# A change to a kernel

A Trainium2 kernel in Tile. Each change is traced through the code before it is run; then its result is given, and at the end why.

## The inputs

From the reference program:

~~~python
kernel_name = 'mk_prb_d4_jaxref_r8_3b6b15'
~~~

The reference program's inputs, by name, type and shape:

~~~text
L0_attn_x: float32 [4, 1024, 128]
L0_attn_Wk: float32 [128, 128]
L0_attn_Wv: float32 [128, 128]
L0_attn_Wq: float32 [128, 128]
L0_attn_Wout: float32 [128, 128]
L0_attn_W0: float32 [128, 128]
L0_attn_W1: float32 [128, 128]
L0_attn_Wg_decay: float32 [1, 128]
L0_attn_bg_decay: float32 [1]
L0_attn_Wg_lr: float32 [1, 128]
L0_attn_bg_lr: float32 [1]
L0_attn_Wg_mom: float32 [1, 128]
L0_attn_bg_mom: float32 [1]
L0_ffn_w12: float32 [8, 512, 128]
L0_ffn_w3: float32 [8, 128, 256]
L0_ffn_gate_w: float32 [8, 128]
L1_attn_Wq: float32 [128, 128]
L1_attn_bq: float32 [128]
L1_attn_Wk: float32 [128, 128]
L1_attn_bk: float32 [128]
L1_attn_Wv: float32 [128, 128]
L1_attn_bv: float32 [128]
L1_attn_Wo: float32 [128, 128]
L1_attn_bo: float32 [128]
L1_ffn_w_gate: int32 [384, 128]
L1_ffn_w_up: int32 [384, 128]
L1_ffn_w_down: int32 [128, 384]
L2_attn_ln_g: float32 [128]
L2_attn_ln_b: float32 [128]
L2_attn_mix_w: float32 [128, 1, 3]
L2_attn_mix_b: float32 [128]
L2_attn_Wi: float32 [128, 128]
L2_attn_bi: float32 [128]
L2_attn_Wsin: float32 [128, 32]
L2_attn_bsin: float32 [32]
L2_attn_Wd: float32 [128, 32]
L2_attn_bd: float32 [32]
L2_attn_Wsel: float32 [128, 32]
L2_attn_bsel: float32 [32]
L2_attn_Wso: float32 [32, 128]
L2_attn_bso: float32 [128]
L2_attn_Wg: float32 [128, 128]
L2_attn_bg: float32 [128]
L2_attn_Wout: float32 [128, 128]
L2_attn_bout: float32 [128]
L2_ffn_w_gate: int32 [384, 128]
L2_ffn_w_up: int32 [384, 128]
L2_ffn_w_down: int32 [128, 384]
L3_attn_pos_phases: float32 [2048, 128]
L3_attn_Wpv: float32 [128, 128]
L3_attn_bpv: float32 [128]
L3_attn_Wk: float32 [128, 128]
L3_attn_bk: float32 [128]
L3_attn_Wkv: float32 [128, 128]
L3_attn_bkv: float32 [128]
L3_attn_Wg1: float32 [256, 128]
L3_attn_bg1: float32 [128]
L3_attn_Wg2: float32 [128, 1]
L3_attn_bg2: float32 [1]
L3_attn_Wb1: float32 [128, 64]
L3_attn_bb1: float32 [64]
L3_attn_Wb2: float32 [64, 2]
L3_attn_bb2: float32 [2]
L3_attn_ln_g: float32 [128]
L3_attn_ln_b: float32 [128]
L3_attn_Wo: float32 [128, 128]
L3_attn_bo: float32 [128]
L3_ffn_w_gate: float32 [352, 128]
L3_ffn_w_up: float32 [352, 128]
L3_ffn_w_down: float32 [128, 352]
~~~

## The kernel

This version passes the check below.

~~~python
import math
from contextlib import ExitStack
import concourse.bass as bass
import concourse.tile as tile
from concourse import mybir
from concourse.masks import make_identity, make_upper_triangular
from concourse._compat import with_exitstack
F32 = mybir.dt.float32
I32 = mybir.dt.int32
AF = mybir.ActivationFunctionType
ALU = mybir.AluOpType
AX = mybir.AxisListType
P = 128
D = 128
B = 4
L = 1024
NT = L // P
NTT = B * NT
TB = 512
NBLK = B * L // TB
E = 8
HM = 256
HID = 384
NHC = HID // P
SD = 32
I3 = 352
W3P = 88
QB = 16
LN_EPS = 1e-5
GRAD_SCALE = 2.0 / 512.0
ERR_CLIP = 5.0
DEQ = 1.0 / 127.0
RSQRT_D = 1.0 / math.sqrt(D)
PI = math.pi
SIN_MAX = 3.1415925
ROUND_MAGIC = 12582912.0
C1 = 6.28125
C2 = 0.00193500518798828125
C3 = 2.0 * PI - C1 - C2
TWO_PI_HI = 6.2831854820251465
TWO_PI_LO = 2.0 * PI - TWO_PI_HI
W0_COLS = [("Wk", 128), ("WkT", 128), ("W0T", 128), ("WvT", 128), ("W1", 128), ("W1T", 128),
           ("Wq", 128), ("WoutT", 128), ("WgT", 3), ("gate_wT", E)]
W1_COLS = [("WqT", 128), ("WkvT", 256), ("WoT", 128), ("bq", 1)]
W2_COLS = [("Wi", 128), ("Wg", 128), ("Wout", 128), ("Wsin", SD), ("Wd", SD), ("Wsel", SD),
           ("Wso", 128), ("ln_g", 1), ("ln_b", 1), ("mix_w", 3), ("mix_b", 1), ("bi", 1),
           ("bg", 1), ("bso", 1), ("bsin", 1), ("bd", 1), ("bsel", 1)]
W3_COLS = [("Wpv", 128), ("Wkv", 128), ("Wk", 128), ("Wg1a", 128), ("Wg1b", 128), ("Wb1", 64),
           ("Wo", 128), ("Wg2", 1), ("Wb2", 2), ("bg1", 1), ("bb1", 1), ("ln_g", 1), ("ln_b", 1)]
ROW_COLS = [("bg0", 3), ("bkv1", 256), ("bo1", 128), ("bout2", 128), ("bpvkv3", 256),
            ("bk3", 128), ("bo3", 128), ("bg23", 1), ("bb23", 2)]
def _width(cols):
    return sum(n for _, n in cols)
def _cut(t, cols):
    out, at = {}, 0
    for name, n in cols:
        out[name] = t[:, at : at + n]
        at += n
    return out
@with_exitstack
def decoder4_kernel(
    ctx: ExitStack,
    tc: tile.TileContext,
    x_in: bass.AP,
    w0: bass.AP,
    w12T: bass.AP,
    w3T: bass.AP,
    w1: bass.AP,
    wgu1: bass.AP,
    wd1: bass.AP,
    w2: bass.AP,
    wgu2: bass.AP,
    wd2: bass.AP,
    w3: bass.AP,
    phases: bass.AP,
    wgate3: bass.AP,
    wup3: bass.AP,
    wdown3: bass.AP,
    rows: bass.AP,
    out: bass.AP,
):
    nc = tc.nc
    V, S, G, T = nc.vector, nc.scalar, nc.gpsimd, nc.tensor
    const = ctx.enter_context(tc.tile_pool(name="const", bufs=1))
    state = ctx.enter_context(tc.tile_pool(name="state", bufs=1))
    small = ctx.enter_context(tc.tile_pool(name="small", bufs=2))
    psum = ctx.enter_context(tc.tile_pool(name="psum", bufs=6, space=bass.MemoryType.PSUM))
    psacc = ctx.enter_context(tc.tile_pool(name="psacc", bufs=2, space=bass.MemoryType.PSUM))
    n_ps = [0]
    def ps(name="ps"):
        n_ps[0] += 1
        return psum.tile([P, 512], F32, tag="ps", name=f"{name}_{n_ps[0]}")
    x = []
    for b in range(B):
        xb = state.tile([P, NT, D], F32, tag=f"x{b}", name=f"x{b}")
        nc.sync.dma_start(out=xb, in_=x_in[b].rearrange("(j p) d -> p j d", p=P))
        x.append(xb)
    l0 = ExitStack()
    l0w = l0.enter_context(tc.tile_pool(name="l0w", bufs=1))
    l0p = l0.enter_context(tc.tile_pool(name="l0p", bufs=2))
    w0_sb = l0w.tile([P, _width(W0_COLS)], F32, tag="w0", name="w0_sb")
    G.dma_start(out=w0_sb, in_=w0)
    W0 = _cut(w0_sb, W0_COLS)
    rows_sb = const.tile([P, _width(ROW_COLS)], F32, tag="rows", name="rows_sb")
    G.dma_start(out=rows_sb, in_=rows.partition_broadcast(P))
    R = _cut(rows_sb, ROW_COLS)
    w12_sb = l0w.tile([P, E, 2 * HM], F32, tag="w12", name="w12_sb")
    nc.sync.dma_start(out=w12_sb.rearrange("p e h -> p (e h)"), in_=w12T)
    w3e_sb = l0w.tile([P, E, 2, D], F32, tag="w3e", name="w3e_sb")
    nc.sync.dma_start(out=w3e_sb.rearrange("p e c d -> p (e c d)"), in_=w3T)
    ident = const.tile([P, P], F32, tag="ident", name="ident")
    make_identity(nc, ident)
    ones = const.tile([P, P], F32, tag="ones", name="ones")
    G.memset(ones, 1.0)
    tri = const.tile([P, P], F32, tag="tri", name="tri")
    make_upper_triangular(nc, tri, val=1.0, diag=True)
    tri_s = const.tile([P, P], F32, tag="tri_s", name="tri_s")
    make_upper_triangular(nc, tri_s, val=1.0, diag=False)
    eps_c = const.tile([P, 1], F32, tag="eps", name="eps_c")
    G.memset(eps_c, LN_EPS)
    hpi_c = const.tile([P, 1], F32, tag="hpi", name="hpi_c")
    G.memset(hpi_c, PI / 2.0)
    w1_sb = const.tile([P, _width(W1_COLS)], F32, tag="w1", name="w1_sb")
    G.dma_start(out=w1_sb, in_=w1)
    W1 = _cut(w1_sb, W1_COLS)
    w2_sb = const.tile([P, _width(W2_COLS)], F32, tag="w2", name="w2_sb")
    G.dma_start(out=w2_sb, in_=w2)
    W2 = _cut(w2_sb, W2_COLS)
    w3_sb = const.tile([P, _width(W3_COLS)], F32, tag="w3", name="w3_sb")
    G.dma_start(out=w3_sb, in_=w3)
    W3 = _cut(w3_sb, W3_COLS)
    ffn_i, ffn_w = [], []
    for i, (gu, dn) in enumerate(((wgu1, wd1), (wgu2, wd2))):
        gui = l0w.tile([P, 2 * HID], I32, tag=f"gui{i}", name=f"gui{i}")
        nc.sync.dma_start(out=gui, in_=gu)
        dni = l0w.tile([P, NHC * D], I32, tag=f"dni{i}", name=f"dni{i}")
        nc.sync.dma_start(out=dni, in_=dn)
        ffn_i.append((gui, dni))
    xn = [state.tile([P, NT, D], F32, tag=f"xn{b}", name=f"xn{b}") for b in range(B)]
    xnT = [state.tile([P, L + 2], F32, tag=f"xnT{b}", name=f"xnT{b}") for b in range(B)]
    for b in range(B):
        G.memset(xnT[b][:, 0:1], 0.0)
        G.memset(xnT[b][:, L + 1 : L + 2], 0.0)
    def blk(t, i):
        c = 1 + (i % 2) * TB
        return t[i // 2][:, c : c + TB]
    def layernorm(src, dst):
        st = small.tile([P, NT, 6], F32, tag="ln_st", name="ln_st")
        mv = small.tile([P, NT, 2], F32, tag="ln_mv", name="ln_mv")
        for j in range(NT):
            V.bn_stats(st[:, j, :], src[:, j, :])
        for j in range(NT):
            V.bn_aggr(mv[:, j, :], st[:, j, :])
        rstd = small.tile([P, NT], F32, tag="ln_rstd", name="ln_rstd")
        S.activation(rstd, mv[:, :, 1], AF.Sqrt, bias=eps_c)
        V.reciprocal(rstd, rstd)
        for j in range(NT):
            V.tensor_scalar(
                dst[:, j, :], src[:, j, :], mv[:, j, 0:1], rstd[:, j : j + 1],
                ALU.subtract, ALU.mult,
            )
    def to_features(src, dst, g=None, bias=None):
        for h in range(2):
            pt = ps("pt")
            for j in range(4):
                T.transpose(pt[:, j * P : (j + 1) * P], src[:, 4 * h + j, :], ident)
            cols = dst[:, 1 + h * TB : 1 + (h + 1) * TB]
            if g is None:
                S.copy(cols, pt)
            else:
                S.activation(cols, pt, AF.Identity, bias=bias, scale=g)
    def mm(o, lhsT, rhs, start=True, stop=True):
        T.matmul(o, lhsT, rhs, start=start, stop=stop)
    def prologue():
        for b in range(B):
            layernorm(x[b], xn[b])
        for b in range(B):
            to_features(xn[b], xnT[b])
    def add_psum(i, p):
        h = (i % 2) * 4
        xv = x[i // 2][:, h : h + 4, :].rearrange("p j d -> p (j d)")
        V.tensor_tensor(xv, p, xv, ALU.add)
    def add_row(b, row, also=None):
        if also is not None:
            G.tensor_tensor(x[b], x[b], also, ALU.add)
        G.tensor_tensor(x[b], x[b], row.unsqueeze(1).to_broadcast([P, NT, D]), ALU.add)
    def ffn(guf, dnf, pool):
        for i in range(NBLK):
            xT = blk(xnT, i)
            hid = pool.tile([P, NHC, TB], F32, tag="ffn_hid", name="ffn_hid")
            for c in range(NHC):
                pg, pu = ps("pg"), ps("pu")
                mm(pg, guf[:, 0, c, :], xT)
                mm(pu, guf[:, 1, c, :], xT)
                sg = pool.tile([P, TB], F32, tag="ffn_sg", name="ffn_sg")
                S.activation(sg, pg, AF.Silu)
                V.tensor_tensor(hid[:, c, :], sg, pu, ALU.mult)
            po = ps("po")
            for j in range(4):
                for c in range(NHC):
                    mm(po[:, j * D : (j + 1) * D], hid[:, c, j * P : (j + 1) * P], dnf[:, c, :],
                       c == 0, c == NHC - 1)
            add_psum(i, po)
    def fp4(pool, dst, src, np_, n, tag):
        s3 = src.rearrange("p (n k) -> p n k", k=QB)
        d3 = dst.rearrange("p (n k) -> p n k", k=QB)
        def bc(t):
            return t[:np_, :].unsqueeze(2).to_broadcast([np_, n, QB])
        sc_ = pool.tile([P, n], F32, tag=f"{tag}_sc", name=f"{tag}_sc")
        V.tensor_reduce(sc_[:np_, :], s3, AX.X, ALU.max, apply_absolute_value=True)
        V.tensor_scalar(sc_[:np_, :], sc_[:np_, :], 1.0 / 6.0, 1e-12, ALU.mult, ALU.max)
        rs = pool.tile([P, n], F32, tag=f"{tag}_rs", name=f"{tag}_rs")
        V.reciprocal(rs[:np_, :], sc_[:np_, :])
        V.tensor_scalar(sc_[:np_, :], sc_[:np_, :], 0.5, None, ALU.mult)
        v_ = pool.tile([P, n * QB], F32, tag=f"{tag}_v", name=f"{tag}_v", bufs=1)
        v = v_[:np_, :]
        V.tensor_tensor(v.rearrange("p (n k) -> p n k", k=QB), s3, bc(rs), ALU.mult)
        S.activation(v, v, AF.Abs)
        sg_ = pool.tile([P, n * QB], F32, tag=f"{tag}_sg", name=f"{tag}_sg", bufs=1)
        sg = sg_[:np_, :]
        S.activation(sg, src, AF.Sign)
        c_ = pool.tile([P, n * QB], F32, tag=f"{tag}_c", name=f"{tag}_c", bufs=1)
        c = c_[:np_, :]
        V.tensor_scalar(c, v, 5.0, 2.0, ALU.is_gt, ALU.mult)
        V.scalar_tensor_tensor(c, v, 3.5, c, ALU.is_gt, ALU.add)
        V.scalar_tensor_tensor(c, v, 2.5, c, ALU.is_gt, ALU.add)
        V.tensor_scalar(c, c, 2.0, None, ALU.mult)
        for mid in (1.75, 1.25, 0.75, 0.25):
            V.scalar_tensor_tensor(c, v, mid, c, ALU.is_gt, ALU.add)
        V.tensor_tensor(c.rearrange("p (n k) -> p n k", k=QB),
                        c.rearrange("p (n k) -> p n k", k=QB), bc(sc_), ALU.mult)
        G.tensor_tensor(d3, c.rearrange("p (n k) -> p n k", k=QB),
                        sg.rearrange("p (n k) -> p n k", k=QB), ALU.mult)
    prologue()
    psc = ps("psc")
    for t in range(NTT):
        b, j = divmod(t, NT)
        mm(psc[:, t * E : (t + 1) * E], xnT[b][:, 1 + j * P : 1 + (j + 1) * P], W0["gate_wT"])
    NS = NTT * E
    def l0t(tag, n=NS):
        return l0w.tile([P, n], F32, tag=tag, name=tag)
    def by_e(t):
        return t.rearrange("p (t e) -> p t e", e=E)
    def over_e(t):
        return t.unsqueeze(2).to_broadcast([P, NTT, E])
    rank = l0w.tile([P, E], F32, tag="rank", name="rank")
    for e in range(E):
        G.memset(rank[:, e : e + 1], float(E - e))
    sc = l0t("sc")
    V.tensor_copy(sc, psc[:, :NS])
    best, hot = [], []
    for n in range(2):
        m = l0t(f"m{n}", NTT)
        V.tensor_reduce(m, by_e(sc), AX.X, ALU.max)
        w = l0t("w")
        V.tensor_tensor(by_e(w), by_e(sc), over_e(m), ALU.is_equal)
        V.tensor_tensor(by_e(w), by_e(w), rank.unsqueeze(1).to_broadcast([P, NTT, E]), ALU.mult)
        k = l0t("k", NTT)
        V.tensor_reduce(k, by_e(w), AX.X, ALU.max)
        oh = l0t(f"oh{n}")
        V.tensor_tensor(by_e(oh), by_e(w), over_e(k), ALU.is_equal)
        if n == 0:
            V.scalar_tensor_tensor(sc, oh, -3.0e38, sc, ALU.mult, ALU.add)
        best.append(m)
        hot.append(oh)
    e2 = l0t("e2", NTT)
    V.tensor_tensor(e2, best[1], best[0], ALU.subtract)
    S.activation(e2, e2, AF.Exp)
    p1 = l0t("p1", NTT)
    V.tensor_scalar(p1, e2, 1.0, None, ALU.add)
    V.reciprocal(p1, p1)
    p2 = l0t("p2", NTT)
    V.tensor_tensor(p2, e2, p1, ALU.mult)
    probs = l0t("probs")
    V.tensor_tensor(by_e(hot[0]), by_e(hot[0]), over_e(p1), ALU.mult)
    V.tensor_tensor(by_e(hot[1]), by_e(hot[1]), over_e(p2), ALU.mult)
    V.tensor_tensor(probs, hot[0], hot[1], ALU.add)
    tok_sum = l0w.tile([P, B], F32, tag="tok_sum", name="tok_sum")
    for b in range(B):
        V.tensor_reduce(tok_sum[:, b : b + 1], xnT[b][:, 1 : L + 1], AX.X, ALU.add)
    mean_c = l0w.tile([P, 1], F32, tag="mean_c", name="mean_c")
    V.tensor_reduce(mean_c, tok_sum, AX.X, ALU.add)
    mean_b = l0w.tile([P, P], F32, tag="mean_b", name="mean_b")
    V.tensor_scalar(mean_b, ones, mean_c, 1.0 / (B * L), ALU.mult, ALU.mult)
    pgt = ps("pgt")
    mm(pgt[:, 0:3], mean_b, W0["WgT"])
    gates = l0w.tile([P, 3], F32, tag="gates", name="gates")
    V.tensor_tensor(gates, pgt[:, 0:3], R["bg0"], ALU.add)
    S.activation(gates, gates, AF.Tanh, scale=0.5)
    V.tensor_scalar(gates, gates, 0.5, 0.5, ALU.mult, ALU.add)
    keep = l0w.tile([P, 1], F32, tag="keep", name="keep")
    V.tensor_scalar(keep, gates[:, 0:1], -1.0, 1.0, ALU.mult, ALU.add)
    nlr = l0w.tile([P, 1], F32, tag="nlr", name="nlr")
    V.tensor_scalar(nlr, gates[:, 1:2], -1.0, None, ALU.mult)
    mom0 = l0w.tile([P, 1], F32, tag="mom0", name="mom0")
    V.tensor_scalar(mom0, gates[:, 2:3], 0.0, None, ALU.mult)
    nWvT = l0w.tile([P, P], F32, tag="nWvT", name="nWvT")
    V.tensor_scalar(nWvT, W0["WvT"], -1.0, None, ALU.mult)
    pk = ps("pk")
    mm(pk[:, :P], W0["Wk"], W0["W0T"])
    WkW0 = l0w.tile([P, P], F32, tag="WkW0", name="WkW0")
    V.tensor_copy(WkW0, pk[:, :P])
    g1_ps = psacc.tile([P, 512], F32, tag="acc", name="g1_ps")
    g0_ps = psacc.tile([P, 512], F32, tag="acc", name="g0_ps")
    for i in range(NBLK):
        xT = blk(xnT, i)
        pp = ps("pp")
        mm(pp, WkW0, xT)
        s = l0p.tile([P, TB], F32, tag="s", name="s")
        S.activation(s, pp, AF.Tanh, scale=0.5)
        V.tensor_scalar(s, s, 0.5, 0.5, ALU.mult, ALU.add)
        a1 = l0p.tile([P, TB], F32, tag="a1", name="a1")
        V.tensor_tensor(a1, s, pp, ALU.mult)
        pe = ps("pe")
        mm(pe, nWvT, xT, True, False)
        mm(pe, W0["W1T"], a1, False, True)
        er = l0p.tile([P, TB], F32, tag="er", name="er")
        V.tensor_scalar(er, pe, ERR_CLIP, -ERR_CLIP, ALU.min, ALU.max)
        pd = ps("pd")
        mm(pd, W0["W1"], er)
        sp = l0p.tile([P, TB], F32, tag="sp", name="sp")
        V.scalar_tensor_tensor(sp, s, 1.0, a1, ALU.subtract, ALU.mult)
        G.tensor_tensor(sp, s, sp, ALU.subtract)
        d1 = l0p.tile([P, TB], F32, tag="d1", name="d1")
        V.tensor_tensor(d1, sp, pd, ALU.mult)
        tok = {}
        for nm, src in (("a1", a1), ("er", er), ("d1", d1)):
            pt = ps("ptk")
            for j in range(4):
                T.transpose(pt[:, j * P : (j + 1) * P], src[:, j * P : (j + 1) * P], ident)
            tt = l0p.tile([P, 4, P], F32, tag=f"{nm}_tok", name=f"{nm}_tok")
            S.copy(tt.rearrange("p j d -> p (j d)"), pt)
            tok[nm] = tt
        for j in range(4):
            first, last = i == 0 and j == 0, i == NBLK - 1 and j == 3
            mm(g1_ps[:, :P], tok["er"][:, j, :], tok["a1"][:, j, :], first, last)
            mm(g0_ps[:, :P], xn[i // 2][:, (i % 2) * 4 + j, :], tok["d1"][:, j, :], first, last)
    def stepped(w, g_ps, name):
        c = l0w.tile([P, P], F32, tag=f"{name}_c", name=f"{name}_c")
        V.tensor_scalar(c, g_ps, GRAD_SCALE, 1.0, ALU.mult, ALU.min)
        V.tensor_scalar(c, c, -1.0, None, ALU.max)
        V.tensor_scalar(c, c, nlr, mom0, ALU.mult, ALU.add)
        n = l0w.tile([P, P], F32, tag=name, name=name)
        V.scalar_tensor_tensor(n, w, keep, c, ALU.mult, ALU.add)
        return n
    W1n = stepped(W0["W1"], g1_ps[:, :P], "W1n")
    g0x = l0w.tile([P, P], F32, tag="g0x", name="g0x")
    V.tensor_copy(g0x, g0_ps[:, :P])
    pg0 = ps("pg0")
    mm(pg0[:, :P], W0["WkT"], g0x)
    W0nT = stepped(W0["W0T"], pg0[:, :P], "W0nT")
    pn = ps("pn")
    mm(pn[:, :P], W0["Wq"], W0nT)
    WqW0n = l0w.tile([P, P], F32, tag="WqW0n", name="WqW0n")
    V.tensor_copy(WqW0n, pn[:, :P])
    pm = ps("pm")
    mm(pm[:, :P], W1n, W0["WoutT"])
    W1nWo = l0w.tile([P, P], F32, tag="W1nWo", name="W1nWo")
    V.tensor_copy(W1nWo, pm[:, :P])
    for i, (gui, dni) in enumerate(ffn_i):
        guf = const.tile([P, 2, NHC, P], F32, tag=f"guf{i}", name=f"guf{i}")
        V.tensor_scalar(guf.rearrange("p a c h -> p (a c h)"), gui, DEQ, None, ALU.mult)
        dnf = const.tile([P, NHC, D], F32, tag=f"dnf{i}", name=f"dnf{i}")
        V.tensor_scalar(dnf.rearrange("p c d -> p (c d)"), dni, DEQ, None, ALU.mult)
        ffn_w.append((guf, dnf))
    chunks = [(0, 128), (128, 128), (256, 96)]
    PCS = const.tile([P, NT, 2, D], F32, tag="PCS", name="PCS")
    wq_T = const.tile([P, 2, I3], F32, tag="wq_T", name="wq_T")
    wd_T = const.tile([P, 3, D], F32, tag="wd_T", name="wd_T")
    with tc.tile_pool(name="prep", bufs=1) as prep:
        ph = prep.tile([P, NT, D], F32, tag="ph", name="ph")
        nc.sync.dma_start(out=ph, in_=phases.rearrange("(j p) d -> p j d", p=P))
        kr = prep.tile([P, NT, D], F32, tag="kr", name="kr")
        for consts in ((C1, C2, C3), (TWO_PI_HI, TWO_PI_LO)):
            V.tensor_scalar(kr, ph, 1.0 / (2.0 * PI), ROUND_MAGIC, ALU.mult, ALU.add)
            V.tensor_scalar(kr, kr, -ROUND_MAGIC, None, ALU.add)
            for cst in consts:
                V.scalar_tensor_tensor(ph, kr, -cst, ph, ALU.mult, ALU.add)
        V.tensor_scalar(ph, ph, SIN_MAX, -SIN_MAX, ALU.min, ALU.max)
        S.activation(PCS[:, :, 1, :], ph, AF.Sin)
        S.activation(ph, ph, AF.Abs)
        S.activation(PCS[:, :, 0, :], ph, AF.Sin, bias=hpi_c, scale=-1.0)
        for a, src in enumerate((wgate3, wup3)):
            wn = prep.tile([W3P, 4, D], F32, tag="wn", name="wn")
            nc.sync.dma_start(out=wn, in_=src.rearrange("(c p) d -> p c d", p=W3P))
            wn2 = wn.rearrange("p c d -> p (c d)")
            fp4(prep, wn2, wn2, W3P, 4 * D // QB, "qw")
            pt = ps("ptw")
            for c in range(4):
                T.transpose(pt[:, c * W3P : (c + 1) * W3P], wn[:, c, :], ident[:W3P, :W3P])
            S.copy(wq_T[:, a, :], pt[:, :I3])
        wdn = prep.tile([P, I3], F32, tag="wdn", name="wdn")
        nc.sync.dma_start(out=wdn, in_=wdown3)
        fp4(prep, wdn, wdn, P, I3 // QB, "qd")
        pt = ps("ptd")
        for c, (o, n) in enumerate(chunks):
            T.transpose(pt[:n, c * P : c * P + P], wdn[:, o : o + n], ident)
        for c, (o, n) in enumerate(chunks):
            S.copy(wd_T[:n, c, :], pt[:n, c * P : c * P + P])
    for i in range(NBLK):
        xT = blk(xnT, i)
        for e in range(E):
            hid = l0p.tile([P, 2, TB], F32, tag="moe_hid", name="moe_hid")
            for c in range(2):
                ph1, ph2 = ps("ph1"), ps("ph2")
                mm(ph1, w12_sb[:, e, c * P : (c + 1) * P], xT)
                mm(ph2, w12_sb[:, e, HM + c * P : HM + (c + 1) * P], xT)
                sg = l0p.tile([P, TB], F32, tag="moe_sg", name="moe_sg")
                S.activation(sg, ph1, AF.Silu)
                V.tensor_tensor(hid[:, c, :], sg, ph2, ALU.mult)
            po = ps("pmoe")
            for j in range(4):
                for c in range(2):
                    mm(po[:, j * D : (j + 1) * D], hid[:, c, j * P : (j + 1) * P],
                       w3e_sb[:, e, c, :], c == 0, c == 1)
            for j in range(4):
                t = 4 * i + j
                xv = x[i // 2][:, (i % 2) * 4 + j, :]
                V.scalar_tensor_tensor(
                    xv, po[:, j * D : (j + 1) * D], probs[:, t * E + e : t * E + e + 1], xv,
                    ALU.mult, ALU.add,
                )
        pq = ps("pq")
        mm(pq, WqW0n, xT)
        hq = l0p.tile([P, TB], F32, tag="hq", name="hq")
        S.activation(hq, pq, AF.Silu)
        pr = ps("pr")
        for j in range(4):
            mm(pr[:, j * D : (j + 1) * D], hq[:, j * P : (j + 1) * P], W1nWo)
        add_psum(i, pr)
    l0.close()
    l12 = ExitStack()
    big = l12.enter_context(tc.tile_pool(name="big", bufs=4))
    with tc.tile_pool(name="l1p", bufs=2) as l1p:
        prologue()
        for b in range(B):
            add_row(b, R["bo1"])
        for b in range(B):
            QT = big.tile([P, L + 2], F32, tag="b2", name="QT")
            for h in range(2):
                pq = ps("pq1")
                mm(pq, W1["WqT"], blk(xnT, 2 * b + h))
                z = l1p.tile([P, TB], F32, tag="qz", name="qz")
                S.activation(z, pq, AF.Identity, bias=W1["bq"])
                t = l1p.tile([P, TB], F32, tag="qt", name="qt")
                V.tensor_scalar(t, z, 0.0, None, ALU.min)
                S.activation(t, t, AF.Exp)
                V.scalar_tensor_tensor(QT[:, h * TB : (h + 1) * TB], z, 0.0, t, ALU.max, ALU.add)
            kv_ps = psacc.tile([P, 512], F32, tag="acc", name="kv_ps")
            ks_ps = psacc.tile([P, 512], F32, tag="acc", name="ks_ps")
            for jj in range(NT // 2):
                pkv = ps("pkv")
                for u in range(2):
                    j = 2 * jj + u
                    mm(pkv[:, u * 256 : (u + 1) * 256], xnT[b][:, 1 + j * P : 1 + (j + 1) * P],
                       W1["WkvT"])
                kv = l1p.tile([P, 2, 256], F32, tag="kv", name="kv")
                V.tensor_tensor(
                    kv, pkv.rearrange("p (u c) -> p u c", u=2),
                    R["bkv1"].unsqueeze(1).to_broadcast([P, 2, 256]), ALU.add,
                )
                kt = l1p.tile([P, 2, D], F32, tag="kt", name="kt")
                V.tensor_scalar(kt, kv[:, :, 0:D], 0.0, None, ALU.min)
                S.activation(kt, kt, AF.Exp)
                kk = l1p.tile([P, 2, D], F32, tag="kk", name="kk")
                V.scalar_tensor_tensor(kk, kv[:, :, 0:D], 0.0, kt, ALU.max, ALU.add)
                for u in range(2):
                    first, last = jj == 0 and u == 0, jj == NT // 2 - 1 and u == 1
                    mm(kv_ps[:, :D], kv[:, u, D:256], kk[:, u, :], first, last)
                    mm(ks_ps[:, 0:1], kk[:, u, :], ones[:, 0:1], first, last)
            kvT = l1p.tile([P, D], F32, tag="kvT", name="kvT")
            V.tensor_copy(kvT, kv_ps[:, :D])
            po = ps("pkvo")
            mm(po[:, :D], kvT, W1["WoT"])
            aug = l1p.tile([P, D + 1], F32, tag="aug", name="aug")
            V.tensor_copy(aug[:, :D], po[:, :D])
            V.tensor_scalar(aug[:, D : D + 1], ks_ps[:, 0:1], 1e-6, None, ALU.add)
            for j in range(NT):
                pc = ps("pc")
                mm(pc[:, : D + 1], QT[:, j * P : (j + 1) * P], aug)
                rz = l1p.tile([P, 1], F32, tag="rz", name="rz")
                V.reciprocal(rz, pc[:, D : D + 1])
                V.scalar_tensor_tensor(
                    x[b][:, j, :], pc[:, :D], rz, x[b][:, j, :], ALU.mult, ALU.add
                )
        ffn(*ffn_w[0], l1p)
    with tc.tile_pool(name="l2p", bufs=2) as l2p, tc.tile_pool(name="l2s", bufs=1) as l2s:
        prologue()
        hT, mixT = [], []
        for b in range(B):
            hn = l2p.tile([P, NT, D], F32, tag="hn", name="hn")
            layernorm(xn[b], hn)
            add_row(b, R["bout2"], xn[b])
            h = big.tile([P, L + 2], F32, tag="b1", name="hT")
            G.memset(h[:, 0:1], 0.0)
            G.memset(h[:, L + 1 : L + 2], 0.0)
            to_features(hn, h, g=W2["ln_g"], bias=W2["ln_b"])
            mx = big.tile([P, L + 2], F32, tag="b2", name="mixT")
            mv = mx[:, 1 : L + 1]
            V.tensor_scalar(mv, h[:, 1 : L + 1], W2["mix_w"][:, 1:2], W2["mix_b"],
                            ALU.mult, ALU.add)
            V.scalar_tensor_tensor(mv, h[:, 0:L], W2["mix_w"][:, 0:1], mv, ALU.mult, ALU.add)
            V.scalar_tensor_tensor(mv, h[:, 2 : L + 2], W2["mix_w"][:, 2:3], mv,
                                   ALU.mult, ALU.add)
            hT.append(h)
            mixT.append(mx)
        par = {}
        for nm, w, bias, fn in (("xs", "Wsin", "bsin", AF.Tanh), ("dec", "Wd", "bd", AF.Sigmoid),
                                ("sel", "Wsel", "bsel", AF.Sigmoid)):
            t = l2s.tile([P, L], F32, tag=nm, name=nm)
            for h in range(2):
                pst = ps("pst")
                for b in range(B):
                    mm(pst[b * SD : (b + 1) * SD, :], W2[w], blk(mixT, 2 * b + h))
                S.activation(t[:, h * TB : (h + 1) * TB], pst, fn, bias=W2[bias])
            par[nm] = t
        drive = l2s.tile([P, L], F32, tag="drive", name="drive")
        V.scalar_tensor_tensor(drive, par["dec"], 1.0, par["xs"], ALU.subtract, ALU.mult)
        states = l2s.tile([P, L], F32, tag="states", name="states")
        V.tensor_tensor_scan(states, par["dec"], drive, 0.0, ALU.mult, ALU.subtract)
        V.tensor_tensor(states, par["sel"], states, ALU.mult)
        for i in range(NBLK):
            b, h = divmod(i, 2)
            mT = blk(mixT, i)
            pu, pgg, py = ps("pu2"), ps("pgg"), ps("py")
            mm(pu, W2["Wi"], mT)
            u = l2p.tile([P, TB], F32, tag="u", name="u")
            S.activation(u, pu, AF.Tanh, bias=W2["bi"])
            mm(pgg, W2["Wg"], mT)
            g = l2p.tile([P, TB], F32, tag="g", name="g")
            S.activation(g, pgg, AF.Sigmoid, bias=W2["bg"])
            rb = slice(b * SD, (b + 1) * SD)
            mm(py, W2["Wso"][rb, :], states[rb, h * TB : (h + 1) * TB])
            y = l2p.tile([P, TB], F32, tag="y", name="y")
            V.scalar_tensor_tensor(y, py, W2["bso"], u, ALU.add, ALU.subtract)
            V.tensor_tensor(y, y, g, ALU.mult)
            V.tensor_tensor(y, y, u, ALU.add)
            po = ps("po2")
            for j in range(4):
                mm(po[:, j * D : (j + 1) * D], y[:, j * P : (j + 1) * P], W2["Wout"])
            add_psum(i, po)
        ffn(*ffn_w[1], l2p)
    l12.close()
    with tc.tile_pool(name="l3s", bufs=1) as l3s:
        prologue()
        for b in range(B):
            add_row(b, R["bo3"], xn[b])
        plg = psacc.tile([P, 512], F32, tag="acc", name="plg")
        with tc.tile_pool(name="l3g", bufs=2) as l3g:
            for b in range(B):
                ghT = l3g.tile([P, L + 2], F32, tag="ghT", name="ghT")
                G.memset(ghT[:, L + 1 : L + 2], 0.0)
                bhT = l3g.tile([P, L + 2], F32, tag="bhT", name="bhT")
                for h in range(2):
                    c = 1 + h * TB
                    pgh, pbh = ps("pgh"), ps("pbh")
                    mm(pgh, W3["Wg1a"], xnT[b][:, c : c + TB], True, False)
                    mm(pgh, W3["Wg1b"], xnT[b][:, c - 1 : c - 1 + TB], False, True)
                    S.activation(ghT[:, c : c + TB], pgh, AF.Gelu, bias=W3["bg1"])
                    mm(pbh[:64, :], W3["Wb1"], xnT[b][:, c : c + TB])
                    S.activation(bhT[:64, c : c + TB], pbh[:64, :], AF.Gelu, bias=W3["bb1"][:64, :])
                for j in range(NT):
                    o = (b * NT + j) * 4
                    c = 1 + j * P
                    mm(plg[:, o : o + 1], ghT[:, c : c + P], W3["Wg2"])
                    mm(plg[:, o + 1 : o + 2], ghT[:, c + 1 : c + 1 + P], W3["Wg2"])
                    mm(plg[:, o + 2 : o + 4], bhT[:64, c : c + P], W3["Wb2"][:64, :])
        lg = l3s.tile([P, NTT, 4], F32, tag="lg", name="lg")
        V.tensor_copy(lg.rearrange("p t c -> p (t c)"), plg[:, : NTT * 4])
        gate = l3s.tile([P, NTT, 2], F32, tag="gate", name="gate")
        S.activation(gate, lg[:, :, 0:2], AF.Sigmoid, bias=R["bg23"])
        bl = l3s.tile([P, NTT, 2], F32, tag="bl", name="bl")
        V.tensor_tensor(bl, lg[:, :, 2:4], R["bb23"].unsqueeze(1).to_broadcast([P, NTT, 2]),
                        ALU.add)
        bm = l3s.tile([P, NTT], F32, tag="bm", name="bm")
        V.tensor_reduce(bm, bl, AX.X, ALU.max)
        V.tensor_tensor(bl, bl, bm.unsqueeze(2).to_broadcast([P, NTT, 2]), ALU.subtract)
        S.activation(bl, bl, AF.Exp)
        V.tensor_reduce(bm, bl, AX.X, ALU.add)
        V.reciprocal(bm, bm)
        V.tensor_tensor(bl, bl, bm.unsqueeze(2).to_broadcast([P, NTT, 2]), ALU.mult)
        g1c = l3s.tile([P, NTT], F32, tag="g1c", name="g1c")
        V.tensor_copy(g1c, gate[:, :, 0])
        gx = l3s.tile([P, B, NT + 1], F32, tag="gx", name="gx")
        G.memset(gx[:, :, 0:1], 0.0)
        for b in range(B):
            V.tensor_tensor_scan(gx[:, b, 1 : NT + 1], ones[:, :NT],
                                 g1c[:, b * NT : (b + 1) * NT], 0.0, ALU.mult, ALU.add)
        gxc = l3s.tile([P, B, NT], F32, tag="gxc", name="gxc")
        V.tensor_copy(gxc, gx[:, :, 0:NT])
        pgc = ps("pgc")
        mm(pgc[:, :NTT], tri, g1c, True, False)
        mm(pgc[:, :NTT], ones, gxc.rearrange("p b j -> p (b j)"), False, True)
        gcs = l3s.tile([P, NTT], F32, tag="gcs", name="gcs")
        V.tensor_scalar(gcs, pgc[:, :NTT], 1.0, None, ALU.max)
        S.activation(gcs, gcs, AF.Sqrt)
        V.reciprocal(gcs, gcs)
        wpos = l3s.tile([P, NTT], F32, tag="wpos", name="wpos")
        V.tensor_scalar(wpos, bl[:, :, 0], RSQRT_D, None, ALU.mult)
        wkv = l3s.tile([P, NTT], F32, tag="wkv", name="wkv")
        V.scalar_tensor_tensor(wkv, bl[:, :, 1], RSQRT_D, gcs, ALU.mult, ALU.mult)
        with (
            tc.tile_pool(name="l3p", bufs=2) as l3p,
            tc.tile_pool(name="l3f", bufs=2) as l3f,
        ):
            for b in range(B):
                KSC = l3p.tile([P, NT, 2, D], F32, tag="KSC", name="KSC")
                for h in range(2):
                    pk = ps("pk3")
                    for j in range(4):
                        c = 1 + (4 * h + j) * P
                        mm(pk[:, j * D : (j + 1) * D], xnT[b][:, c : c + P], W3["Wk"])
                    th = l3p.tile([P, 4, D], F32, tag="th", name="th")
                    V.tensor_tensor(th, pk.rearrange("p (j d) -> p j d", j=4),
                                    R["bk3"].unsqueeze(1).to_broadcast([P, 4, D]), ALU.add)
                    S.activation(th, th, AF.Tanh)
                    kh = KSC[:, 4 * h : 4 * h + 4, :, :]
                    S.activation(kh[:, :, 1, :], th, AF.Sin, scale=PI)
                    S.activation(th, th, AF.Abs)
                    S.activation(kh[:, :, 0, :], th, AF.Sin, bias=hpi_c, scale=-PI)
                bld = l3p.tile([P, NT, D], F32, tag="bld", name="bld")
                run = None
                for j in range(NT):
                    t = b * NT + j
                    c = 1 + j * P
                    pv = ps("pv3")
                    mm(pv[:, 0:D], xnT[b][:, c : c + P], W3["Wpv"])
                    mm(pv[:, D : 2 * D], xnT[b][:, c + 1 : c + 1 + P], W3["Wkv"])
                    pvk = l3p.tile([P, 2, D], F32, tag="pvk", name="pvk")
                    V.tensor_tensor(pvk.rearrange("p a d -> p (a d)"), pv[:, : 2 * D], R["bpvkv3"],
                                    ALU.add)
                    val = l3p.tile([P, 4, D], F32, tag="val", name="val", bufs=3)
                    V.tensor_tensor(val[:, 0:2, :], PCS[:, j, :, :],
                                    pvk[:, 0:1, :].to_broadcast([P, 2, D]), ALU.mult)
                    V.scalar_tensor_tensor(val[:, 2:4, :], KSC[:, j, :, :], gate[:, t, 1:2],
                                           pvk[:, 1:2, :].to_broadcast([P, 2, D]),
                                           ALU.mult, ALU.mult)
                    pm = ps("pm3")
                    for half, m in ((0, tri), (1, tri_s)):
                        o = pm[:, half * 256 : (half + 1) * 256]
                        r = slice(2 * half, 2 * half + 2)
                        mm(o, m, val[:, r, :], True, run is None)
                        if run is not None:
                            mm(o, ones, run[:, r, :], False, True)
                    if j < NT - 1:
                        if run is None:
                            run = val
                        else:
                            nxt = l3p.tile([P, 4, D], F32, tag="run", name="run")
                            G.tensor_tensor(nxt, run, val, ALU.add)
                            run = nxt
                    pm4 = pm.rearrange("p (a d) -> p a d", a=4)
                    ret = l3p.tile([P, 2, 2, D], F32, tag="ret", name="ret")
                    V.tensor_tensor(ret[:, 0, :, :], pm4[:, 0:2, :], PCS[:, j, :, :], ALU.mult)
                    V.tensor_tensor(ret[:, 1, :, :], pm4[:, 2:4, :], KSC[:, j, :, :], ALU.mult)
                    rsum = l3p.tile([P, 2, D], F32, tag="rsum", name="rsum")
                    G.tensor_tensor(rsum, ret[:, :, 0, :], ret[:, :, 1, :], ALU.add)
                    V.tensor_scalar(bld[:, j, :], rsum[:, 1, :], wkv[:, t : t + 1], None, ALU.mult)
                    V.scalar_tensor_tensor(bld[:, j, :], rsum[:, 0, :], wpos[:, t : t + 1],
                                           bld[:, j, :], ALU.mult, ALU.add)
                layernorm(bld, bld)
                lnT = l3p.tile([P, L + 2], F32, tag="lnT", name="lnT", bufs=1)
                to_features(bld, lnT, g=W3["ln_g"], bias=W3["ln_b"])
                for h in range(2):
                    po = ps("po3")
                    for j in range(4):
                        c = 1 + (4 * h + j) * P
                        mm(po[:, j * D : (j + 1) * D], lnT[:, c : c + P], W3["Wo"])
                    add_psum(2 * b + h, po)
                for h in range(2):
                    i = 2 * b + h
                    xq = l3f.tile([P, 4, D], F32, tag="xq", name="xq")
                    fp4(l3f, xq.rearrange("p j d -> p (j d)"),
                        xn[b][:, 4 * h : 4 * h + 4, :].rearrange("p j d -> p (j d)"),
                        P, 4 * D // QB, "qx")
                    pt = ps("ptx")
                    for j in range(4):
                        T.transpose(pt[:, j * P : (j + 1) * P], xq[:, j, :], ident)
                    xqT = l3f.tile([P, TB], F32, tag="xqT", name="xqT")
                    S.copy(xqT, pt)
                    hh = l3f.tile([P, 4, I3], F32, tag="hh", name="hh")
                    for j in range(4):
                        pg, pu = ps("pg3"), ps("pu3")
                        mm(pg[:, :I3], xqT[:, j * P : (j + 1) * P], wq_T[:, 0, :])
                        mm(pu[:, :I3], xqT[:, j * P : (j + 1) * P], wq_T[:, 1, :])
                        sg = l3f.tile([P, I3], F32, tag="sg3", name="sg3")
                        S.activation(sg, pg[:, :I3], AF.Silu)
                        V.tensor_tensor(hh[:, j, :], sg, pu[:, :I3], ALU.mult)
                    hf = hh.rearrange("p j f -> p (j f)")
                    fp4(l3f, hf, hf, P, 4 * I3 // QB, "qh")
                    hqT = l3f.tile([P, 3, TB], F32, tag="hqT", name="hqT", bufs=1)
                    for c, (o, n) in enumerate(chunks):
                        pt = ps("pth")
                        for j in range(4):
                            T.transpose(pt[:n, j * P : (j + 1) * P], hh[:, j, o : o + n], ident)
                        S.copy(hqT[:n, c, :], pt[:n, :])
                    po = ps("pof")
                    for j in range(4):
                        for c, (o, n) in enumerate(chunks):
                            mm(po[:, j * D : (j + 1) * D], hqT[:n, c, j * P : (j + 1) * P],
                               wd_T[:n, c, :], c == 0, c == 2)
                    add_psum(i, po)
                    nc.sync.dma_start(
                        out=out[b, h * TB : (h + 1) * TB, :].rearrange("(j p) d -> p j d", p=P),
                        in_=x[b][:, 4 * h : 4 * h + 4, :],
                    )
def _layouts(a):
    import numpy as np
    a = {k: np.asarray(v) for k, v in a.items()}
    def pack(cols, parts):
        full = []
        for name, n in cols:
            p = parts[name]
            p = p.reshape(p.shape[0], -1)
            if p.shape[0] < P:
                p = np.concatenate([p, np.zeros((P - p.shape[0], p.shape[1]), p.dtype)])
            assert p.shape == (P, n), (name, p.shape)
            full.append(p)
        return np.ascontiguousarray(np.concatenate(full, axis=1))
    p0 = lambda n: a["L0_attn_" + n]
    p1 = lambda n: a["L1_attn_" + n]
    p2 = lambda n: a["L2_attn_" + n]
    p3 = lambda n: a["L3_attn_" + n]
    four = lambda v: np.concatenate([v] * B, axis=0)
    out = {"x_in": a["L0_attn_x"]}
    out["w0"] = pack(W0_COLS, {
        "Wk": p0("Wk"), "WkT": p0("Wk").T, "W0T": p0("W0").T, "WvT": p0("Wv").T,
        "W1": p0("W1"), "W1T": p0("W1").T, "Wq": p0("Wq"), "WoutT": p0("Wout").T,
        "WgT": np.concatenate([p0("Wg_decay"), p0("Wg_lr"), p0("Wg_mom")]).T,
        "gate_wT": a["L0_ffn_gate_w"].T,
    })
    out["w12T"] = a["L0_ffn_w12"].transpose(2, 0, 1).reshape(P, -1)
    out["w3T"] = (
        a["L0_ffn_w3"].reshape(E, D, 2, P).transpose(3, 0, 2, 1).reshape(P, -1)
    )
    out["w1"] = pack(W1_COLS, {
        "WqT": p1("Wq").T, "WkvT": np.concatenate([p1("Wk"), p1("Wv")]).T,
        "WoT": p1("Wo").T, "bq": p1("bq"),
    })
    for i in (1, 2):
        f = lambda n: a[f"L{i}_ffn_" + n]
        out[f"wgu{i}"] = np.concatenate([f("w_gate"), f("w_up")]).T
        out[f"wd{i}"] = f("w_down").reshape(D, NHC, P).transpose(2, 1, 0).reshape(P, -1)
    out["w2"] = pack(W2_COLS, {
        "Wi": p2("Wi"), "Wg": p2("Wg"), "Wout": p2("Wout"), "Wsin": p2("Wsin"), "Wd": p2("Wd"),
        "Wsel": p2("Wsel"), "Wso": four(p2("Wso")), "ln_g": p2("ln_g"), "ln_b": p2("ln_b"),
        "mix_w": p2("mix_w"), "mix_b": p2("mix_b"), "bi": p2("bi"), "bg": p2("bg"),
        "bso": p2("bso"), "bsin": four(p2("bsin")), "bd": four(p2("bd")),
        "bsel": four(p2("bsel")),
    })
    out["w3"] = pack(W3_COLS, {
        "Wpv": p3("Wpv"), "Wkv": p3("Wkv"), "Wk": p3("Wk"), "Wg1a": p3("Wg1")[:D],
        "Wg1b": p3("Wg1")[D:], "Wb1": p3("Wb1"), "Wo": p3("Wo"), "Wg2": p3("Wg2"),
        "Wb2": p3("Wb2"), "bg1": p3("bg1"), "bb1": p3("bb1"), "ln_g": p3("ln_g"),
        "ln_b": p3("ln_b"),
    })
    out["phases"] = p3("pos_phases")[:L]
    out["wgate3"] = a["L3_ffn_w_gate"]
    out["wup3"] = a["L3_ffn_w_up"]
    out["wdown3"] = a["L3_ffn_w_down"]
    out["rows"] = np.concatenate([
        p0("bg_decay"), p0("bg_lr"), p0("bg_mom"), p1("bk"), p1("bv"), p1("bo"), p2("bout"),
        p3("bpv"), p3("bkv"), p3("bk"), p3("bo"), p3("bg2"), p3("bb2"),
    ])
    return {k: np.ascontiguousarray(v) for k, v in out.items()}
_INS = ["x_in", "w0", "w12T", "w3T", "w1", "wgu1", "wd1", "w2", "wgu2", "wd2", "w3", "phases",
        "wgate3", "wup3", "wdown3", "rows"]
def kernel(**inputs):
    import concourse.bacc as _bacc
    import concourse.tile as _tile
    from concourse import mybir as _mybir
    from concourse.bass_utils import run_bass_kernel_spmd as _run
    laid = _layouts(inputs)
    nc = _bacc.Bacc("TRN2", target_bir_lowering=False, num_devices=1)
    arrays, args = {}, []
    for name in _INS:
        v = laid[name]
        arrays[f"in_{name}_dram"] = v
        args.append(nc.dram_tensor(f"in_{name}_dram", v.shape, _mybir.dt.from_np(v.dtype),
                                   kind="ExternalInput").ap())
    args.append(nc.dram_tensor("out_0_dram", (B, L, D), F32, kind="ExternalOutput").ap())
    with _tile.TileContext(nc) as tc:
        decoder4_kernel(tc, *args)
    r = _run(nc, [arrays], core_ids=[0])
    return r.results[0]["out_0_dram"]
~~~

## The check

Each version is built for the chip and then run in the instruction-level simulator with its race detector on. The run must end, and the outputs must be finite and agree with the reference within bounds. A version can fail by a data race, a semaphore race, a deadlock, NaN or inf, wrong values, a read of memory that it has not written, or a refusal by the build. The simulator fills memory that was never written with NaN and refuses most reads of bytes that still belong to an earlier tile. Tile gives a tile its slot at its first write; tiles of one tag take their slots in the order in which the code first writes them, while other ready work may be reordered; a deadlock over slots is found when the kernel is built. The race detector takes semaphore waits and drains, with what follows from them, as order. Queue order serves between TensorE's matmuls and transposes, except in the row-tile case below; on another engine it does not order a compute instruction's write after an earlier compute instruction's read, whatever the distance. It also counts as data races, when nothing orders them, two engines on one PSUM bank and 32-partition quadrant, reads included; two matmuls from different row tiles of one tiling mode into one bank and quadrant; and two Pool instructions in which different Q7 cores both read or both write the same 16 partitions, the cores being counted from each operand's start partition. A wait on an engine's compute instruction covers its earlier compute instructions. Most reads of SBUF or PSUM bytes last written under another tensor's name are refused, padding included.

## Change 1, to the kernel above

~~~diff
--- before.py
+++ after.py
@@ -26,6 +26,10 @@
 I3 = 352
 W3P = 88
 QB = 16
+NS8 = NTT * E
+NX = 71
+NXG = (NX + 3) // 4
+RND = 8388608.0
 LN_EPS = 1e-5
 GRAD_SCALE = 2.0 / 512.0
 ERR_CLIP = 5.0
@@ -86,6 +90,11 @@
     small = ctx.enter_context(tc.tile_pool(name="small", bufs=2))
     psum = ctx.enter_context(tc.tile_pool(name="psum", bufs=6, space=bass.MemoryType.PSUM))
     psacc = ctx.enter_context(tc.tile_pool(name="psacc", bufs=2, space=bass.MemoryType.PSUM))
+    dram = ctx.enter_context(tc.tile_pool(name="dram", bufs=1, space=bass.MemoryType.DRAM))
+    xs_d = dram.tile([NXG * 4 * P, D], F32, tag="xs_d", name="xs_d")
+    ys_d = dram.tile([NX * P, D], F32, tag="ys_d", name="ys_d")
+    zeros = const.tile([P, D], F32, tag="zeros", name="zeros")
+    V.memset(zeros, 0.0)
     n_ps = [0]
     def ps(name="ps"):
         n_ps[0] += 1
@@ -136,6 +145,11 @@
         dni = l0w.tile([P, NHC * D], I32, tag=f"dni{i}", name=f"dni{i}")
         nc.sync.dma_start(out=dni, in_=dn)
         ffn_i.append((gui, dni))
+    for g in range(NXG):
+        nc.sync.dma_start(
+            out=xs_d[4 * g * P : 4 * (g + 1) * P, :].rearrange("(p u) d -> p u d", u=4),
+            in_=zeros.unsqueeze(1).to_broadcast([P, 4, D]),
+        )
     xn = [state.tile([P, NT, D], F32, tag=f"xn{b}", name=f"xn{b}") for b in range(B)]
     xnT = [state.tile([P, L + 2], F32, tag=f"xnT{b}", name=f"xnT{b}") for b in range(B)]
     for b in range(B):
@@ -271,10 +285,58 @@
     V.reciprocal(p1, p1)
     p2 = l0t("p2", NTT)
     V.tensor_tensor(p2, e2, p1, ALU.mult)
-    probs = l0t("probs")
-    V.tensor_tensor(by_e(hot[0]), by_e(hot[0]), over_e(p1), ALU.mult)
-    V.tensor_tensor(by_e(hot[1]), by_e(hot[1]), over_e(p2), ALU.mult)
-    V.tensor_tensor(probs, hot[0], hot[1], ALU.add)
+    ohs = l0t("ohs")
+    V.tensor_tensor(ohs, hot[0], hot[1], ALU.add)
+    pct = ps("pct")
+    mm(pct[:, 0:NS], tri_s, ohs)
+    mm(pct[:, NS : 2 * NS], ones, ohs)
+    tot = l0t("sc")
+    tot3 = tot.rearrange("p (e t) -> p e t", t=NTT)
+    V.tensor_copy(tot3, pct[:, NS : 2 * NS].rearrange("p (t e) -> p e t", e=E))
+    cont = l0t("cont")
+    G.memset(cont, 1.0)
+    G.memset(cont.rearrange("p (e t) -> p e t", t=NTT)[:, :, 0:1], 0.0)
+    incl = l0t("incl")
+    V.tensor_tensor_scan(incl, cont, tot, 0.0, ALU.mult, ALU.add)
+    incl3 = incl.rearrange("p (e t) -> p e t", t=NTT)
+    n_e = l0t("n_e", E)
+    V.tensor_scalar(n_e, incl3[:, :, NTT - 1], 1.0 / P, 63.5 / P, ALU.mult, ALU.add)
+    V.tensor_scalar(n_e, n_e, RND, -RND, ALU.add, ALU.add)
+    end_e = l0t("end_e", E)
+    V.tensor_tensor_scan(end_e, ones[:, :E], n_e, 0.0, ALU.mult, ALU.add)
+    sta_e = l0t("sta_e", E)
+    V.tensor_tensor(sta_e, end_e, n_e, ALU.subtract)
+    V.tensor_tensor(incl, incl, tot, ALU.subtract)
+    pos = l0t("pos")
+    V.scalar_tensor_tensor(pos.rearrange("p (e t) -> p e t", t=NTT),
+                           sta_e.unsqueeze(2).to_broadcast([P, E, NTT]), float(P), incl3,
+                           ALU.mult, ALU.add)
+    posr = l0t("w")
+    V.tensor_tensor(by_e(posr), pct[:, 0:NS].rearrange("p (t e) -> p t e", e=E),
+                    pos.rearrange("p (e t) -> p t e", t=NTT), ALU.add)
+    slots = []
+    for n in range(2):
+        V.tensor_tensor(hot[n], hot[n], posr, ALU.mult)
+        sl = l0t(f"slf{n}", NTT)
+        V.tensor_reduce(sl, by_e(hot[n]), AX.X, ALU.add)
+        si = const.tile([P, NTT], mybir.dt.uint32, tag=f"slot{n}", name=f"slot{n}")
+        V.tensor_copy(si, sl)
+        slots.append(si)
+    tid = l0w.tile([1, NX + 1, E], F32, tag="tid", name="tid")
+    G.iota(tid, pattern=[[1, NX + 1], [0, E]], base=0, channel_multiplier=0,
+           allow_small_or_imprecise_dtypes=True)
+    V.tensor_tensor(tid, end_e[0:1, :].unsqueeze(1).to_broadcast([1, NX + 1, E]), tid, ALU.is_le)
+    te_f = l0w.tile([1, NX + 1], F32, tag="te_f", name="te_f")
+    V.tensor_reduce(te_f, tid, AX.X, ALU.add)
+    te_i = l0w.tile([1, NX + 1], I32, tag="te_i", name="te_i")
+    V.tensor_scalar(te_i, te_f, float(E - 1), None, ALU.min)
+    for t in range(NTT):
+        b, j = divmod(t, NT)
+        for n in range(2):
+            G.indirect_dma_start(
+                out=xs_d, out_offset=bass.IndirectOffsetOnAxis(ap=slots[n][:, t : t + 1], axis=0),
+                in_=xn[b][:, j, :], in_offset=None,
+            )
     tok_sum = l0w.tile([P, B], F32, tag="tok_sum", name="tok_sum")
     for b in range(B):
         V.tensor_reduce(tok_sum[:, b : b + 1], xnT[b][:, 1 : L + 1], AX.X, ALU.add)
@@ -397,29 +459,58 @@
             T.transpose(pt[:n, c * P : c * P + P], wdn[:, o : o + n], ident)
         for c, (o, n) in enumerate(chunks):
             S.copy(wd_T[:n, c, :], pt[:n, c * P : c * P + P])
+    for g in range(NXG):
+        nt = min(4, NX - 4 * g)
+        rows_g = slice(4 * g * P, (4 * g + nt) * P)
+        xs = l0p.tile([P, 4, D], F32, tag="a1_tok", name="xs")
+        nc.sync.dma_start(out=xs[:, :nt, :],
+                          in_=xs_d[rows_g, :].rearrange("(u p) d -> p u d", p=P))
+        pt = ps("pxs")
+        for u in range(nt):
+            T.transpose(pt[:, u * P : (u + 1) * P], xs[:, u, :], ident)
+        xsT = l0p.tile([P, 4 * P], F32, tag="s", name="xsT")
+        S.copy(xsT[:, : nt * P], pt[:, : nt * P])
+        hT = l0p.tile([P, 4, 2, P], F32, tag="moe_hT", name="moe_hT")
+        exs = []
+        for u in range(nt):
+            lds, (ex,) = nc.values_load_multi_w_load_instructions(
+                te_i[0:1, 4 * g + u : 4 * g + u + 1], engines=[T.engine], min_val=0, max_val=E - 1,
+                skip_runtime_bounds_check_because="a count of experts, cut to the last one's index",
+            )
+            for ld in lds:
+                tc.keep_in_program_order(ld)
+            exs.append(ex)
+            ph = ps("ph")
+            mm(ph, xsT[:, u * P : (u + 1) * P], w12_sb[:, bass.ds(ex, 1), :])
+            sg = l0p.tile([P, HM], F32, tag="sp", name="moe_sg")
+            S.activation(sg, ph[:, :HM], AF.Silu)
+            hid = l0p.tile([P, HM], F32, tag="d1", name="moe_hid")
+            V.tensor_tensor(hid, sg, ph[:, HM:], ALU.mult)
+            ph2 = ps("ph2")
+            for c in range(2):
+                T.transpose(ph2[:, c * P : (c + 1) * P], hid[:, c * P : (c + 1) * P], ident)
+            V.tensor_copy(hT[:, u, :, :].rearrange("p c s -> p (c s)"), ph2[:, : 2 * P])
+        po = ps("pmoe")
+        for u in range(nt):
+            for c in range(2):
+                mm(po[:, u * D : (u + 1) * D], hT[:, u, c, :],
+                   w3e_sb[:, bass.ds(exs[u], 1), c, :], c == 0, c == 1)
+        ys = l0p.tile([P, 4, D], F32, tag="er_tok", name="ys")
+        S.copy(ys[:, :nt, :].rearrange("p u d -> p (u d)"), po[:, : nt * D])
+        nc.sync.dma_start(out=ys_d[rows_g, :].rearrange("(u p) d -> p u d", p=P),
+                          in_=ys[:, :nt, :])
     for i in range(NBLK):
         xT = blk(xnT, i)
-        for e in range(E):
-            hid = l0p.tile([P, 2, TB], F32, tag="moe_hid", name="moe_hid")
-            for c in range(2):
-                ph1, ph2 = ps("ph1"), ps("ph2")
-                mm(ph1, w12_sb[:, e, c * P : (c + 1) * P], xT)
-                mm(ph2, w12_sb[:, e, HM + c * P : HM + (c + 1) * P], xT)
-                sg = l0p.tile([P, TB], F32, tag="moe_sg", name="moe_sg")
-                S.activation(sg, ph1, AF.Silu)
-                V.tensor_tensor(hid[:, c, :], sg, ph2, ALU.mult)
-            po = ps("pmoe")
-            for j in range(4):
-                for c in range(2):
-                    mm(po[:, j * D : (j + 1) * D], hid[:, c, j * P : (j + 1) * P],
-                       w3e_sb[:, e, c, :], c == 0, c == 1)
-            for j in range(4):
-                t = 4 * i + j
-                xv = x[i // 2][:, (i % 2) * 4 + j, :]
-                V.scalar_tensor_tensor(
-                    xv, po[:, j * D : (j + 1) * D], probs[:, t * E + e : t * E + e + 1], xv,
-                    ALU.mult, ALU.add,
+        for j in range(4):
+            t = 4 * i + j
+            xv = x[i // 2][:, (i % 2) * 4 + j, :]
+            for n, pr_ in ((0, p1), (1, p2)):
+                yg = l0p.tile([P, D], F32, tag="yg", name="yg", bufs=6)
+                G.indirect_dma_start(
+                    out=yg, out_offset=None, in_=ys_d,
+                    in_offset=bass.IndirectOffsetOnAxis(ap=slots[n][:, t : t + 1], axis=0),
                 )
+                V.scalar_tensor_tensor(xv, yg, pr_[:, t : t + 1], xv, ALU.mult, ALU.add)
         pq = ps("pq")
         mm(pq, WqW0n, xT)
         hq = l0p.tile([P, TB], F32, tag="hq", name="hq")
~~~

### Trace

1. Hunks in order.
 - Constants: `NX = 71`, `NXG = 18`, `RND = 2^23`; `NS8` is not read in the printed lines.
 - A DRAM pool with `xs_d` (72·128 rows) and `ys_d` (71·128 rows); `zeros` in `const`.
 - 18 sync DMAs zero `xs_d`.
 - `probs` goes; routing arithmetic comes: PSUM `pct`, tags `ohs`, `sc`, `cont`, `incl`, `n_e`, `end_e`, `sta_e`, `pos`, `w`, `slf*`, `slot*`, `tid`, `te_*`, then 64 scatters.
 - The dense expert loop goes; 18 groups of up to 4 tiles come, with registers choosing the expert, on tags `a1_tok`, `s`, `moe_hT`, `sp`, `d1`, `er_tok`.
 - Gathers into `yg` (6 slots) add to `x`.

2. Capacity. `by_e(hot[n])` selects one expert per token and n, so 4096·2 = 8192 rows. Does 71 suffice? The sum of ceil(count/128) is at most (8192 + 8·127)/128 = 71.9, so 71. With `1.0 / P, 63.5 / P`: count 0 gives 0.496, rounded to 0; 1 gives 0.504, to 1; 128 gives 1.496, to 1; 129 gives 1.504, to 2. Adding 2^23 and subtracting it in one instruction rounds between the stages if each stage is fp32; the Trainium skill's VectorE page gives fp32 compute internally. The ceiling holds.

3. Positions. `mm(pct[:, 0:NS], tri_s, ohs)` gives for each token the number of earlier partitions in its tile holding that expert; the `ones` product gives tile totals. Both have start set in one bank, columns 0–255 and 256–511. The second clears bits, not data, and neither group accumulates further, so both halves stand.
 `tot` is ordered (e t); `cont` is 0 at t = 0, so `incl` restarts for each expert. `incl3[:, :, NTT - 1]` is read for the totals before `incl` minus `tot` overwrites it; Tile tracks that pair. `pos` = 128·start + earlier tiles, and `posr` adds the in-tile rank with one PSUM input. For expert 0, tile 0, first holder: 0. The last possible slot is below 71·128 = 9088. Slots are unique and exact in fp32 and uint32.

4. Reused tags. `tot` takes `sc`: the last reads of old `sc` are the second round's max and `is_equal`, before `hot[1]`, on which `ohs` depends. `posr` takes `w`, whose last read makes `oh1`. Neither old tile is needed later, so the single slots can be passed on.

5. Expert of a tile. `tid` is 72×8 of tile numbers; `end_e <= tid` summed counts experts that are finished. Tile 0 with n_0 = 9 gives 0; tile 9 gives 1; a tile past the last end gives 8, cut to 7. Partition 0 of `end_e` carries the same value as the others because the `ones` matmul fills all partitions. Every index stays in 0–7, so the two `bass.ds` operands remain inside `w12_sb` and `w3e_sb`.

6. Could `xs_d` be read unwritten? The zero fills cover rows 0 to 9215, g = 0 to 17, 512 rows each; source `zeros` is memset. Scatters overwrite unique rows afterward. The DMA page warns that two DMAs on one queue are not ordered; here `xs_d` is a Tile tile, whose write-after-write and read-after-write edges Tile turns into completion waits. The loads read 512 rows, and g = 17 has nt = 3: rows 8704–9087, `xs[:, :3]`, `xsT[:, :384]`, `po[:, :384]`. The unwritten fourth quarters are not read.

7. Group arithmetic. `mm(ph, xsT, w12_sb[:, ds, :])` yields slots × 512; its moving shape [P,1,512] has 512 free elements for 512 outputs. Silu covers columns 0–255 and the product reads 256–511. ScalarE and VectorE share that bank, but the VectorE read needs `sg`, so a wait stands between them. Two transposes, a copy, then `hT[:, u, c, :]` contracts 128 hidden rows per c; start on c = 0, stop on c = 1, sequentially for u. Only finished groups lose bits at the next start.
 PSUM: one group takes `pxs`, four pairs, `pmoe` through six `ps` slots; each earlier tile has a reader that needs no later one. `moe_sg` and `moe_hid` are 1 KiB in 2 KiB slots, two each. No cycle appears. At most four expert registers per group are live until the `po` products; `keep_in_program_order` orders their loads.

8. Gather. `ys_d` rows 0–9087 are all written by the 18 stores (17·512 + 384), and every slot lies there. Tile orders the gathers after the stores. `yg` [P, D] times `p1` or `p2` adds to `xv`; first trip t = 0, middle 16, last 31. `p1`, `p2` and `slot*` have their own tags and stay alive. Dropped `probs` has no remaining reader. `xn` is first rewritten in layer 1, behind the scatters.

9. Space peaks while `prep` is open, rounding to 32 bytes. State 49,280; `small` 576; `const` 35,936 + 768 = 36,704. `l0w`: old less `probs` 48,160, new 4096 + 96 + 256 + 2304 + 576 = 7328, so 55,488. `l0p`: 11 tags at 22,528 · 2 = 45,056, plus `yg` 3072, so 48,128. `prep` 22,464. Total 212,640 against about 212,800: under 200 bytes remain. Tight, but inside; layer 3, with roughly 190 KB, is not the peak.

10. Pool neighbours. The two `cont` memsets and `iota` start at partition 0, so a partition belongs to the same core in each. GpSimd touches no PSUM here, and indirect DMA belongs to its queue. The engine rules close this.

11. Forecast: no fault follows from the printed lines. The riskiest access is the gather from `ys_d` by data-dependent rows, closed by 71 tiles being the true maximum and all being stored. Remaining risk is the small margin and the builder's handling of register operands. A pass is expected.

Verdict before the run: it passes the check (chance of passing: 72 in 100).

### Result

The version passed the check. It also gave the right result on a Trainium2 chip.

## Why change 1 passed

A near version produced NaN or inf:

~~~text
NonfiniteError: xs_d_72 has 11520 nan elements, 17.578125%
~~~

From that version to this one:

~~~diff
--- before.py
+++ after.py
@@ -93,5 +93,7 @@
     dram = ctx.enter_context(tc.tile_pool(name="dram", bufs=1, space=bass.MemoryType.DRAM))
     xs_d = dram.tile([NXG * 4 * P, D], F32, tag="xs_d", name="xs_d")
-    ys_d = dram.tile([NXG * 4 * P, D], F32, tag="ys_d", name="ys_d")
+    ys_d = dram.tile([NX * P, D], F32, tag="ys_d", name="ys_d")
+    zeros = const.tile([P, D], F32, tag="zeros", name="zeros")
+    V.memset(zeros, 0.0)
     n_ps = [0]
     def ps(name="ps"):
@@ -144,4 +146,9 @@
         nc.sync.dma_start(out=dni, in_=dn)
         ffn_i.append((gui, dni))
+    for g in range(NXG):
+        nc.sync.dma_start(
+            out=xs_d[4 * g * P : 4 * (g + 1) * P, :].rearrange("(p u) d -> p u d", u=4),
+            in_=zeros.unsqueeze(1).to_broadcast([P, 4, D]),
+        )
     xn = [state.tile([P, NT, D], F32, tag=f"xn{b}", name=f"xn{b}") for b in range(B)]
     xnT = [state.tile([P, L + 2], F32, tag=f"xnT{b}", name=f"xnT{b}") for b in range(B)]
~~~

The riskiest place is the padding between experts. Each expert's rows are rounded up to whole tiles of 128, so the scatters into `xs_d` write 8192 of the 9088 rows that the 71 tiles cover, while the group loads read every row of those tiles. Some rows therefore have no token.

The line that keeps this right is the fill `in_=zeros.unsqueeze(1).to_broadcast([P, 4, D])`, run for g = 0 to 17. It writes all 9216 rows of `xs_d` from `zeros`, which `V.memset(zeros, 0.0)` fills first. Tile orders scatters and loads after it, and the slots are unique, so each later row is either a token or zero.

The near version lacks exactly the memset and the fill. Its message, 11520 NaN elements at 17.578125%, fits one group load: 11520 / 0.17578125 = 65536 elements = 512 rows of 128, so 90 rows had no token. The deciding rule, that memory never written holds NaN, comes from the statement of the check; the message shows it acting on `xs_d`. The smaller `ys_d` in the same diff is harmless: its NX · P = 9088 rows are all stored and every slot lies below 9088.

The trace in hindsight. The forecast was right. Step 6 decided it: it asked whether `xs_d` could be read unwritten and closed that with the zero fills, the very lines whose absence gave the near version its NaN.

One count is false. Step 9 says "11 tags at 22,528 · 2"; without `yg` the pool has ten: `s`, `a1`, `er`, `sp`, `d1`, three `_tok` tags, `hq` and `moe_hT`, 9 · 2048 + 4096 = 22,528 bytes. The bytes, and the total of 212,640, recount correctly.

The result settles the two doubts in step 11, the small margin and the register operands. That step names the `ys_d` gather as riskiest; the near run shows the `xs_d` padding was the exposed read.

To carry over. When a change packs tokens into padded per-expert tiles by scatter and then loads whole tiles, count the rows the scatters leave untouched and find the line that writes them before the first load.
